# A change to a kernel

A Trainium2 kernel in Tile for eight cores. Each change is traced through the code before it is run; then its result is given, and at the end why.

## The inputs

From the reference program:

~~~python
kernel_name = 'mk_conv_preact_d2_conv_nchw64_e1c7c7'
def setup_float32(seed: int = 0):
    np.random.seed(seed)
    _w = jnp.asarray
    def _rec_inputs():
        import jax
        import jax.numpy as jnp
        _gk = jax.random.key(0)
        x = -0.0006537 + 1.001 * jax.random.normal(jax.random.fold_in(_gk, 1), (4, 64, 96, 96), jnp.float32)
        return x
    x = _rec_inputs()
    def _L0_conv_setup():
        import jax, jax.numpy as jnp
        import numpy as np
        key = jax.random.key(0)
        ks = jax.random.split(key, 10)
        B, C, H, W = (4, 64, 96, 96)
        C8 = C // 8
        R = C // 16
        s = 0.05
        return {'x': jax.random.normal(ks[0], (B, C, H, W), dtype=jnp.float32), 'wq': jax.random.normal(ks[1], (C8, C), dtype=jnp.float32) * s, 'bq': jnp.zeros((C8,), dtype=jnp.float32), 'wk': jax.random.normal(ks[2], (C8, C), dtype=jnp.float32) * s, 'bk': jnp.zeros((C8,), dtype=jnp.float32), 'wv': jax.random.normal(ks[3], (C, C), dtype=jnp.float32) * s, 'bv': jnp.zeros((C,), dtype=jnp.float32), 'ca_w1': jax.random.normal(ks[4], (R, C), dtype=jnp.float32) * s, 'ca_w2': jax.random.normal(ks[5], (C, R), dtype=jnp.float32) * s}
    _L0_conv_all = _L0_conv_setup()
    _L0_conv_in = {k: v for k, v in _L0_conv_all.items() if k in ('wq', 'bq', 'wk', 'bk', 'wv', 'bv', 'ca_w1', 'ca_w2', )}
    del _L0_conv_all
    def _L1_conv_setup():
        import jax, jax.numpy as jnp
        import numpy as np
        key = jax.random.key(0)
        ks = jax.random.split(key, 5)
        B, C_in, C_out, H, W, k = (16, 64, 64, 256, 256, 16)
        scale = 1.0 / (C_in * C_out)
        return {'u': jax.random.normal(ks[0], (B, C_in, H, W), dtype=jnp.float32), 'W_pos_re': scale * jax.random.normal(ks[1], (C_in, C_out, k, k), dtype=jnp.float32), 'W_pos_im': scale * jax.random.normal(ks[2], (C_in, C_out, k, k), dtype=jnp.float32), 'W_neg_re': scale * jax.random.normal(ks[3], (C_in, C_out, k, k), dtype=jnp.float32), 'W_neg_im': scale * jax.random.normal(ks[4], (C_in, C_out, k, k), dtype=jnp.float32)}
    _L1_conv_all = _L1_conv_setup()
    _L1_conv_in = {k: v for k, v in _L1_conv_all.items() if k in ('W_pos_re', 'W_pos_im', 'W_neg_re', 'W_neg_im', )}
    del _L1_conv_all
    return {
        "x": x,
        "L0_conv_wq": _L0_conv_in["wq"],
        "L0_conv_bq": _L0_conv_in["bq"],
        "L0_conv_wk": _L0_conv_in["wk"],
        "L0_conv_bk": _L0_conv_in["bk"],
        "L0_conv_wv": _L0_conv_in["wv"],
        "L0_conv_bv": _L0_conv_in["bv"],
        "L0_conv_ca_w1": _L0_conv_in["ca_w1"],
        "L0_conv_ca_w2": _L0_conv_in["ca_w2"],
        "L1_conv_W_pos_re": _L1_conv_in["W_pos_re"],
        "L1_conv_W_pos_im": _L1_conv_in["W_pos_im"],
        "L1_conv_W_neg_re": _L1_conv_in["W_neg_re"],
        "L1_conv_W_neg_im": _L1_conv_in["W_neg_im"],
    }
def setup_inputs():
    return {k: jnp.asarray(v).astype(jnp.bfloat16) for k, v in setup_float32(0).items()}
~~~

## The kernel

This version passes the check below. Parts that the changes do not touch are left out, as marked.

~~~python
import numpy as np
import ml_dtypes
import concourse.bass as bass
from concourse import mybir
from concourse.kernels.custom_comms import mesh
AF = mybir.ActivationFunctionType
OP = mybir.AluOpType
AX = mybir.AxisListType
ET = mybir.EngineType
BF = mybir.dt.bfloat16
F32 = mybir.dt.float32
I32 = mybir.dt.int32
G8 = [list(range(8))]
NPIX = 9216
ROWS = 1152
EPS = 1e-5
# ... lines 17 to 19 left out
def _tables():
# ... lines 21 to 25 left out
    F = np.zeros((8, 128, 9, 8, 2, 64), np.float32)
    G = np.zeros((8, 2, 32, 2, 8, ROWS), np.float32)
    cw = np.where(kw == 0, 1.0, 2.0) / 96.0
    for r in range(8):
# ... lines 30 to 37 left out
        gs = (-s * cw[None, :, None]).transpose(1, 0, 2).reshape(32, 2, 8, ROWS)
        G[r, :, :, 0] = gc.transpose(1, 0, 2, 3)
        G[r, :, :, 1] = gs.transpose(1, 0, 2, 3)
    F = F.reshape(8, 128, 9 * 1024).astype(ml_dtypes.bfloat16)
    G = G.reshape(8, 128, 8 * ROWS).astype(ml_dtypes.bfloat16)
# ... lines 43 to 45 left out
    cst = np.concatenate([gm, 0.5 * fold, fold / NPIX, fold], axis=1).astype(np.float32)
    cb = np.zeros((8, 128, 256), np.float32)
    cb[:, :, 0:128] = np.eye(128)
    cb[0, :, 128] = 96.0
    return F, G, cst, cb.astype(ml_dtypes.bfloat16)
class Kern:
    def __init__(self, tc, ins, outs, pools):
        self.tc, self.nc, self.ins, self.out = tc, tc.nc, ins, outs[0]
        self.cp, self.xp, self.kp, self.sp, self.smp, self.attp, self.ep, self.accp, self.sidep = pools
        self.final = False
    def side(self, dt=F32):
        n = 512 if dt == F32 else 1024
        return self.sidep.tile([128, n], dt, name="side")
    def small(self, n, name, dt=F32, bufs=None):
        return self.smp.tile([128, n], dt, name=name)
    def inv_std(self, gm, ge2, tag):
        nc = self.nc
        nv = self.small(1, tag + "nv")
        nc.vector.scalar_tensor_tensor(nv[:], gm, gm, ge2, OP.mult, OP.subtract)
        n2 = self.small(1, tag + "n2")
        nc.vector.tensor_scalar(n2[:], nv[:], 0.0, EPS, OP.min, OP.subtract)
        sh = self.small(1, tag + "sh", I32)
        nc.vector.tensor_scalar(sh[:], n2[:].bitcast(I32), 1, None, OP.logical_shift_right)
        yi = self.small(1, tag + "yi", I32)
        nc.vector.tensor_scalar(yi[:], sh[:], -1.0, float(0x5F3759DF + 0x40000000), OP.mult, OP.add)
        y = yi[:].bitcast(F32)
        for k in range(2):
            a = self.small(1, f"{tag}a{k}")
            nc.vector.scalar_tensor_tensor(a[:], y, n2[:], y, OP.mult, OP.mult)
            b = self.small(1, f"{tag}b{k}")
            nc.vector.tensor_scalar(b[:], a[:], 0.5, 1.5, OP.mult, OP.add)
            y2 = self.small(1, f"{tag}y{k}")
            nc.vector.tensor_mul(y2[:], y, b[:])
            y = y2[:]
        return y
    def load_x(self, b, first):
        nc = self.nc
        xv = self.ins["x"][b].rearrange("c h w -> c (h w)")
        xt = self.xp.tile([128, 4608], BF, name="xt")
        xo = self.smp.tile([128, 576], BF, name="xo")
        np_ = 3 if first else 1
        w = 4608 // np_
        xh = xv.rearrange("c (h j) -> h c j", h=2)
        for k in range(np_):
            nc.sync.dma_start(out=xt[:, w * k : w * k + w], in_=xh[:, :, w * k : w * k + w])
        if first:
            self.pid_sp = nc.sync.partition_id()
        pid = self.pid_sp
        xa = xv[:, bass.ds(pid * ROWS, 1024)].rearrange("c (h j) -> h c j", h=2)
        xc = xv[:, bass.ds(pid * ROWS + 1024, 128)].rearrange("c (h j) -> h c j", h=2)
        nc.sync.dma_start(out=xo[:, 0:512], in_=xa)
        nc.sync.dma_start(out=xo[:, 512:576], in_=xc)
        return xt, xo
    def setup_dma(self):
        nc, cp, ins = self.nc, self.cp, self.ins
        F, G, cst, cb = _tables()
        self.Fd = nc.inline_tensor(F, name="tabF")
        self.Gd = nc.inline_tensor(G, name="tabG")
        cstd = nc.inline_tensor(cst, name="tabC")
        cbd = nc.inline_tensor(cb, name="tabB")
        self.cbd = cbd
        self.wn = cp.tile([128, 65], BF, name="wn")
        self.w2n = cp.tile([128, 4], BF, name="w2n")
# ... lines 109 to 122 stand in the diff
        q2.dma_start(out=self.wn[80:84, 0:64], in_=ins[pre + "ca_w1"][:, :])
        q2.dma_start(out=self.cst[:], in_=cstd[:, :])
        q2.dma_start(out=self.w2n[0:64, :], in_=ins[pre + "ca_w2"][:, :])
        q2.dma_start(out=self.w2n[64:128, :], in_=ins[pre + "ca_w2"][:, :])
    def late_dma(self):
        nc, cp, ins = self.nc, self.cp, self.ins
        self.F = cp.tile([128, 9, 1024], BF, name="F")
        self.G = cp.tile([128, 8, ROWS], BF, name="G")
        self.wm = cp.tile([128, 2, 64, 32], BF, name="wm")
        nc.sync.dma_start(out=self.cb[:, 128:256], in_=self.cbd[bass.ds(self.pid_sp, 1), :, 128:256].squeeze(0))
        for pn, s in enumerate(("pos", "neg")):
            for ri, t in enumerate(("re", "im")):
                nc.sync.dma_start(out=self.wm[64 * ri : 64 * ri + 64, pn], in_=ins[f"L1_conv_W_{s}_{t}"][:, :, :, :].rearrange("i o h w -> i o (h w)"))
        nc.sync.dma_start(out=self.F[:].rearrange("p a b -> p (a b)"), in_=self.Fd[bass.ds(self.pid_sp, 1), :, :].squeeze(0))
        nc.sync.dma_start(out=self.G[:].rearrange("p a b -> p (a b)"), in_=self.Gd[bass.ds(self.pid_sp, 1), :, :].squeeze(0))
    def setup_mem(self):
        nc, cp = self.nc, self.cp
        self.wvbd = cp.tile([128, 128], BF, name="wvbd")
        self.wk01 = cp.tile([128, 64], BF, name="wk01")
        self.wqrep = cp.tile([128, 256], BF, name="wqrep")
# ... lines 143 to 148 stand in the diff
            nc.gpsimd.memset(t[:], 0.0)
    def setup_w(self):
        nc = self.nc
        ident = self.cb[:, 0:128]
        self.ident = ident
        ps = self.ep.tile([128, 3072], BF, name="e")
        nc.tensor.transpose(ps[0:65, 0:84], self.wn[0:84, 0:65], ident[0:84, 0:84])
        nc.tensor.transpose(ps[64:128, 1024 : 1024 + 84], self.wn[0:84, 0:64], ident[0:84, 0:84], tile_position=(0, 64))
        nc.tensor.transpose(ps[0:4, 2048 : 2048 + 128], self.w2n[:, 0:4], ident)
        c = nc.vector.tensor_copy
        lo, hi = ps[0:65, 0:84], ps[64:128, 1024 : 1024 + 84]
        def rep3(out, src, n):
            c(out.rearrange("p (g o) -> p g o", g=n)[:, :, 0:8], src.unsqueeze(1).to_broadcast([src.shape[0], n, 8]))
        rep3(self.wqrep[0:64, 0:96], lo[0:64, 72:80], 3)
        rep3(self.wqrep[64:128, 128:224], hi[:, 72:80], 3)
        c(self.wk01[0:64, 0:8], lo[0:64, 64:72])
        c(self.wk01[64:128, 32:40], hi[:, 64:72])
# ... lines 166 to 171 stand in the diff
        c(self.w132[0:64, :], lo[0:64, 80:84])
        c(self.w232[:], ps[0:4, 2048 : 2048 + 128])
        yield
    def prep(self, b, st, first):
        nc = self.nc
        if first:
            xt, xo = self.x0
        else:
            xt, xo = self.load_x(b, False)
        st["xo"] = xo
        mv = self.small(2, "mv")
        if first:
            bst = self.sp.tile([128, 6, 6], F32, name="bst")
# ... lines 185 to 191 stand in the diff
            nc.scalar.activation(sink[:], xm, AF.Copy, scale=1.0 / 4608, accum_out=asq[:, 0:1])
            nc.scalar.activation(sink[:], xm, AF.Square, scale=4608**-0.5, accum_out=asq[:, 1:2])
            next(sw)
            for k in range(3):
                nc.vector.bn_stats(bst[:, 3 + k, :], xt[:, 3072 + 512 * k : 3584 + 512 * k])
# ... lines 197 to 238 stand in the diff
                nc.tensor.matmul(p[:, 0:512], lhsT=wq[:, 128 * k : 128 * k + 128], rhs=xo[:, 0:512], start=True, stop=True)
                o, i = qT[:, 512 * k : 512 * k + 512], p[:, 0:512]
            else:
                for h in range(2):
                    nc.tensor.matmul(p[:, 64 * h : 64 * h + 64], lhsT=wq[:, 128 * h : 128 * h + 128], rhs=xo[:, 512:576], start=True, stop=True)
                o, i = qT[:, 1024:1152], p[:, 0:128]
            yield
            nc.vector.tensor_scalar(o, i, kq[:, 1:2], None, OP.add)
# ... lines 247 to 252 stand in the diff
                nc.tensor.matmul(p[32 * g : 32 * g + 32, 0:512], lhsT=wk[:, 32 * h : 32 * h + 32], rhs=xt[:, c0 : c0 + 512], start=True, stop=True, tile_position=(0, 32 * g))
            yield
            nc.vector.tensor_scalar(kT[:, 512 * i : 512 * i + 512], p[0:96, 0:512], kq[0:96, 0:1], None, OP.add)
            yield
        def both(g):
            next(g)
            next(g)
        def vbias():
            wv = self.kp.tile([128, 128], BF, name="wv")
            nc.vector.tensor_scalar(wv[:], self.wvbd[:], r1, None, OP.mult)
            bxb = self.kp.tile([128, 128], F32, name="bxb")
            nc.vector.tensor_copy(bxb[0:65, :], bx[0:65, :].to_broadcast([65, 128]))
            yield
            p = self.side()
            nc.tensor.matmul(p[:, 0:64], lhsT=bxb[0:65, :], rhs=self.wv32[0:65, :], start=True, stop=True)
            vb = self.kp.tile([128, 64], F32, name="vb")
            nc.vector.tensor_copy(vb[:], p[:, 0:64])
            vst["wv"], vst["vb"] = wv, vb
            yield
        def vpiece(e, p=None):
            p = self.side() if p is None else p
            for k in range(4):
                jj = 4 * e + k
                nc.tensor.matmul(p[:, 128 * k : 128 * k + 128], lhsT=xt[:, 128 * jj : 128 * jj + 128], rhs=vst["wv"][:], start=True, stop=True)
            nc.vector.tensor_tensor(
                vT[:, 4 * e : 4 * e + 4].rearrange("p j h c -> p (j h) c"),
                p[:].rearrange("p (j c) -> p j c", c=64),
                vst["vb"][:].unsqueeze(1).to_broadcast([128, 8, 64]),
# ... lines 281 to 296 stand in the diff
            vpiece(6, self.accp.tile([128, 512], F32, name="acc"))
# ... lines 298 to 326 stand in the diff
        nc = self.nc
        e = self.ep.tile([128, 1536], F32, name="e")
        kT, qT = st["kT"], st["qT"]
        if c < 48:
            i, blk = c // 2, c % 2
            for g in range(3):
                r = slice(32 * g, 32 * g + 32)
                nc.tensor.matmul(e[:, 512 * g : 512 * g + 512], lhsT=kT[r, 128 * i : 128 * i + 128], rhs=qT[r, 512 * blk : 512 * blk + 512], start=True, stop=True, tile_position=(32 * g, 0))
        else:
            for i4 in range(4):
                i = 4 * (c - 48) + i4
                for g in range(3):
                    r = slice(32 * g, 32 * g + 32)
                    nc.tensor.matmul(e[:, 512 * g + 128 * i4 : 512 * g + 128 * i4 + 128], lhsT=kT[r, 128 * i : 128 * i + 128], rhs=qT[r, 1024:1152], start=True, stop=True, tile_position=(32 * g, 0))
        return e
    def act(self, e):
        att = self.attp.tile([128, 1536], BF, name="att")
        self.nc.scalar.activation(att[:], e[:], AF.Sigmoid)
        return att
    def av_pair(self, st, i, atts, gs):
        nc, acc, vT = self.nc, st["acc"], st["vT"]
        for g in gs:
            kt = 24 * g + i
            w = vT[:, kt % 36, kt // 36, :]
            for h in range(2):
                nc.tensor.matmul(acc[64 * h : 64 * h + 64, :], lhsT=w, rhs=atts[h][:, 512 * g : 512 * g + 512], start=(i == 0 and g == 0), stop=(i == 23 and g == 2), tile_position=(0, 64 * h))
    def av_c(self, st, cc, att):
        nc, acc, vT = self.nc, st["acc"], st["vT"]
        for i4 in range(4):
            for g in range(3):
                kt = 24 * g + 4 * cc + i4
                w = vT[:, kt % 36, kt // 36, :]
                o = 512 * g + 128 * i4
                for h in range(2):
                    nc.tensor.matmul(acc[64 * h : 64 * h + 64, 0:64], lhsT=w, rhs=att[:, o + 64 * h : o + 64 * h + 64], start=(cc == 0 and i4 == 0 and g == 0), stop=(cc == 5 and i4 == 3 and g == 2), tile_position=(0, 64 * h))
    def evac(self, st, lo, n):
        nc = self.nc
        if lo == 0:
            st["o"] = self.sp.tile([128, 576], BF, name="o")
            st["sa"] = self.small(4, "sa")
            st["sc"] = self.small(4, "sc")
        s = st["sa"] if lo == 0 else st["sc"]
        nc.vector.scalar_tensor_tensor(st["o"][:, lo : lo + n], st["xo"][:, lo : lo + n], st["r1"], st["acc"][:, 0:n], OP.mult, OP.add, accum_out=s[:, 0:1])
    def stats(self, st, lo, n):
        nc = self.nc
        s = st["sa"] if lo == 0 else st["sc"]
        o, x = st["o"][:, lo : lo + n], st["xo"][:, lo : lo + n]
        j = self.sp.tile([128, 512], BF, name="junk")
        cost = (0, 100 + n)
        nc.vector.scalar_tensor_tensor(j[:, 0:n], o, 1.0, o, OP.mult, OP.mult, accum_out=s[:, 1:2])
        yield cost
        nc.vector.scalar_tensor_tensor(j[:, 0:n], o, 1.0, x, OP.mult, OP.mult, accum_out=s[:, 2:3])
        yield cost
        nc.vector.reduce_max(s[:, 3:4], o, axis=AX.X)
        yield cost
    def trans(self, st, src, k, main, tail):
        nc, id_ = self.nc, self.ident
        TT = st["TT"]
        ps = self.side(BF)
        if main:
            for i in range(4):
                nc.tensor.transpose(ps[:, 128 * i : 128 * i + 128], src[:, 128 * i : 128 * i + 128], id_)
        if tail:
            for h in range(2):
                p = slice(64 * h, 64 * h + 64)
                nc.tensor.transpose(ps[p, 512:576], src[p, 512:576], id_[p, p], tile_position=(64 * h, 64 * h))
        if main:
            nc.vector.tensor_copy(TT[:, 0:8, k, :].rearrange("p (h i) c -> p i h c", h=2), ps[:, 0:512].rearrange("p (i h c) -> p i h c", h=2, c=64))
        if tail:
            nc.vector.tensor_copy(TT[:, 8, k, :], ps[:, 512:576])
    def tail(self, b, st):
        nc, tc = self.nc, self.tc
        TT = self.sp.tile([128, 9, 2, 64], BF, name="TT")
        st["TT"] = TT
        o, xo, r1, b1, gs = st["o"], st["xo"], st["r1"], st["b1"], st["gs"]
        self.trans(st, xo, 1, True, True)
        yield (350, 400, 1)
        self.trans(st, o, 0, True, False)
        yield (300, 300, 1)
        yield from self.stats(st, 0, 512)
        while "cdone" not in st:
            yield "idle"
        self.trans(st, o, 0, False, True)
        yield (100, 150, 1)
        for _ in self.stats(st, 512, 64):
            pass
        pay = self.sp.tile([128, 8, 68], F32, name="pay")
        payb = pay[:, :, 0:64].bitcast(BF)
        s4 = self.small(4, "s4")
        nc.vector.tensor_add(s4[:, 0:3], st["sa"][:, 0:3], st["sc"][:, 0:3])
        nc.vector.tensor_max(s4[:, 3:4], st["sa"][:, 3:4], st["sc"][:, 3:4])
        nc.vector.tensor_copy(pay[:, :, 64:68], s4[:].unsqueeze(1).to_broadcast([128, 8, 4]))
        yield (0, 900)
        for q in range(2):
            ps = self.side()
            for t in range(9):
                nc.tensor.matmul(ps[:], lhsT=TT[:, t].rearrange("p k c -> p (k c)"), rhs=self.F[:, t, 512 * q : 512 * q + 512], start=(t == 0), stop=(t == 8))
                if t % 2 == 1:
                    yield (530, 0, int(t == 1))
            nc.vector.tensor_copy(payb[:, 4 * q : 4 * q + 4, :], ps[:].rearrange("p (j k) -> p j k", k=128))
            yield (270, 600, 1)
        rec = self.sp.tile([128, 8, 68], F32, name="rec")
        recb = rec[:, :, 0:64].bitcast(BF)
        mesh.tile_mesh_alltoall_device(tc, rec[:], pay[:], replica_groups=G8)
        yield ("wait", 4)
        rst = rec[:, :, 64:68]
# ... lines 433 to 438 stand in the diff
        nc.vector.tensor_copy(m3[:], ps[:, 0:3])
        yield (60, 800, 1)
        am = self.small(2, "am")
        nc.vector.tensor_copy(am[0:64, 1:2], sg[64:128, 3:4])
        nc.vector.tensor_max(am[0:64, 1:2], am[0:64, 1:2], sg[0:64, 3:4])
# ... lines 444 to 449 stand in the diff
        hs = self.sp.tile([4, 1], F32, name="hs")
# ... lines 451 to 456 stand in the diff
        nc.vector.tensor_add(t1[:], mo[:, 0:1], m3[:, 0:1])
        nc.vector.scalar_tensor_tensor(mo[:, 1:2], t1[:], b1[:], m3[:, 1:2], OP.mult, OP.add)
        nc.vector.scalar_tensor_tensor(mo[:, 2:3], gs[:, 2:3], b1[:], m3[:, 2:3], OP.mult, OP.add)
        yield (0, 500)
        ps = self.side()
        nc.tensor.matmul(ps[:, 0:1], lhsT=self.w232[:], rhs=hs[:], start=True, stop=True)
        s = self.small(1, "s")
        nc.scalar.activation(s[:], ps[:, 0:1], AF.Sigmoid)
        yield (60, 0, 1)
        yield ("wait", 1)
        me = self.small(2, "me")
        nc.vector.scalar_tensor_tensor(me[:, 0:1], mo[:, 0:1], s[:], gs[:, 2:3], OP.mult, OP.add)
        t2 = self.small(1, "t2")
        nc.vector.scalar_tensor_tensor(t2[:], mo[:, 1:2], s[:], mo[:, 2:3], OP.mult, OP.add)
# ... lines 471 to 476 stand in the diff
        nc.vector.tensor_copy(g2[:], ps[:, 0:2])
        r2 = self.inv_std(g2[:, 0:1], g2[:, 1:2], "n2")
        yield (60, 2200, 1)
        sb1 = self.small(1, "sb1")
        nc.vector.tensor_mul(sb1[:], s[:], b1[:])
        gd = self.small(1, "gd")
        nc.vector.tensor_mul(gd[0:64, :], s[0:64, :], r2[0:64, :])
        nc.vector.tensor_copy(gd[64:128, :], r2[64:128, :])
        D = self.sp.tile([128, 128], BF, name="D")
        nc.vector.tensor_scalar(D[:], self.cst[:, 384:512], gd[:], None, OP.mult)
        dcv = self.small(1, "dcv")
        nc.vector.tensor_sub(dcv[:], sb1[:], g2[:, 0:1])
        nc.vector.tensor_mul(dcv[:], dcv[:], r2)
# ... lines 490 to 495 stand in the diff
            nc.tensor.matmul(ps[:, 0:128], lhsT=D[:], rhs=recb[:, r, :], start=False, stop=(r == 7))
        U = self.sp.tile([128, 64, 2], BF, name="U")
        nc.vector.tensor_copy(U[0:64].rearrange("p m k -> p k m"), ps[0:64, 0:128].rearrange("p (k m) -> p k m", m=64))
# ... lines 499 to 504 stand in the diff
            nc.tensor.matmul(ps[64 * par : 64 * par + 64, 2 * m2 : 2 * m2 + 2], lhsT=self.wm[:, m // 32, :, m % 32], rhs=U[:, m, :], start=True, stop=True, tile_position=(0, 64 * par))
            if m % 14 == 13:
                yield (500, 0, int(m == 13))
# ... lines 508 to 513 stand in the diff
            nc.tensor.transpose(ps[p, 0:64], vm[p, :], self.ident[p, p], tile_position=(64 * h, 64 * h))
        vh = self.sp.tile([128, 64], BF, name="vh")
        nc.vector.tensor_copy(vh[:], ps[:, 0:64])
        va = self.sp.tile([128, 8, 64], BF, name="va")
        mesh.tile_mesh_allgather_device(tc, va[:], vh[:], "R P F -> S P R F", replica_groups=G8)
        yield (80, 200, 1)
        base = self.sp.tile([128, 576], F32, name="base")
        nc.vector.scalar_tensor_tensor(base[:], o[:], s[:], xo[:], OP.mult, OP.add)
        yield (0, 700)
        yield ("wait", 3)
        fin = self.sp.tile([128, 576], BF, name="fin")
        ps = self.side()
        for r in range(8):
            for h in range(2):
                nc.tensor.matmul(ps[64 * h : 64 * h + 64, :], lhsT=va[:, r, :], rhs=self.G[:, r, 512 * h : 512 * h + 512], start=(r == 0), stop=(r == 7), tile_position=(0, 64 * h))
            if r % 2 == 1 and r < 7:
                yield (530, 0, int(r == 1))
        nc.vector.scalar_tensor_tensor(fin[:, 0:512], base[:, 0:512], sb1[:], ps[:], OP.add, OP.add)
        yield (530, 620, 1)
        ps = self.side()
        for r in range(8):
            for h in range(2):
                nc.tensor.matmul(ps[64 * h : 64 * h + 64, 0:64], lhsT=va[:, r, :], rhs=self.G[:, r, 1024 + 64 * h : 1088 + 64 * h], start=(r == 0), stop=(r == 7), tile_position=(0, 64 * h))
        nc.vector.scalar_tensor_tensor(fin[:, 512:576], base[:, 512:576], sb1[:], ps[:, 0:64], OP.add, OP.add)
        fa = self.sp.tile([128, 8, 576], BF, name="fa")
        mesh.tile_mesh_allgather_device(tc, fa[:], fin[:], "R P F -> S P R F", replica_groups=G8)
        yield (500, 150, 1)
        yield ("wait", 6)
        ov = self.out[b].rearrange("c h w -> c (h w)").rearrange("c (r j) -> c r j", r=8)
        q2 = nc.scalar if self.final else nc.sync
        for h in range(2):
            nc.sync.dma_start(out=ov[:, :, 512 * h : 512 * h + 512], in_=fa[64 * h : 64 * h + 64, :, 0:512])
            q2.dma_start(out=ov[:, :, 1024 + 64 * h : 1088 + 64 * h], in_=fa[64 * h : 64 * h + 64, :, 512:576])
        yield (0, 0)
    def run(self):
        self.setup_mem()
        self.setup_dma()
        self.x0 = self.load_x(0, True)
        self.late_dma()
        sts = [dict() for _ in range(4)]
        preps = [self.prep(b, sts[b], b == 0) for b in range(4)]
        def to_mark(g):
            for v in g:
                if v == "mark":
                    return
# ... lines 559 to 613 stand in the diff
                    es.append(self.echunk(sts[b + 1], c + 2 - 54))
                if pend:
                    self.av_pair(*pend)
                    pend = None
                if c < 48:
                    if c == 47:
                        self.av_pair(st, 23, (prev, att), (0, 1, 2))
                    elif c % 2:
                        self.av_pair(st, c // 2, (prev, att), (0, 1))
                        pend = (st, c // 2, (prev, att), (2,))
                    prev = att
                else:
                    self.av_c(st, c - 48, att)
                if c == 47:
                    self.evac(st, 0, 512)
                    st["acc"] = self.accp.tile([128, 512], F32, name="acc")
                    tq.append([self.tail(b, st), slot + 1])
                if c == 53:
                    self.evac(st, 512, 64)
                    st["cdone"] = True
                slot += 1
                side_work()
        self.final = True
        for ent in tq:
            for _ in ent[0]:
                pass
def kernel(tc, ins, outs):
    with (
        tc.sbuf_pool(name="cst", bufs=1) as cp,
        tc.sbuf_pool(name="xp", bufs=2) as xp,
        tc.sbuf_pool(name="kp", bufs=2) as kp,
        tc.sbuf_pool(name="sp", bufs=2) as sp,
        tc.sbuf_pool(name="smp", bufs=4) as smp,
        tc.sbuf_pool(name="attp", bufs=5) as attp,
        tc.psum_pool(name="ep", bufs=2) as ep,
        tc.psum_pool(name="accp", bufs=1) as accp,
        tc.psum_pool(name="sidep", bufs=1) as sidep,
    ):
        k = Kern(tc, ins, outs, (cp, xp, kp, sp, smp, attp, ep, accp, sidep))
        with tc.manual_schedule(engines={ET.PE, ET.Activation, ET.DVE, ET.SP}):
            k.run()
~~~

## The check

Each version is built for the chip and then run in the instruction-level simulator with its race detector on. The run must end, and the outputs must be finite and agree with the reference within bounds. A version can fail by a data race, a semaphore race, a deadlock, NaN or inf, wrong values, a read of memory that it has not written, or a refusal by the build. The simulator fills memory that was never written with NaN and refuses most reads of bytes that still belong to an earlier tile. Tile gives a tile its slot at its first write; tiles of one tag take their slots in the order in which the code first writes them, while other ready work may be reordered; a deadlock over slots is found when the kernel is built.

## Change 1, to the kernel above

~~~diff
--- before.py
+++ after.py
@@ -109,14 +109,17 @@
         self.cst = cp.tile([128, 512], F32, name="cst")
         self.cb = cp.tile([128, 256], BF, name="cb")
         self.epst = cp.tile([128, 2], F32, name="epst")
-        nc.gpsimd.memset(self.wn[:], 0.0)
-        nc.gpsimd.memset(self.epst[:, 0:1], EPS)
+        nc.vector.memset(self.wn[64:96, 64:65], 0.0)
+        nc.vector.memset(self.epst[:, 0:1], EPS)
+        self.bz = cp.tile([128, 1], F32, name="bz")
+        nc.gpsimd.memset(self.bz[:], 0.0)
+        nc.gpsimd.memset(self.bz[64:65, :], 1.0)
         pre = "L0_conv_"
         q, q2 = nc.scalar, nc.gpsimd
+        q.dma_start(out=self.cb[:, 0:128], in_=nc.inline_tensor(cb[0, :, 0:128], name="tabI")[:, :])
         q.dma_start(out=self.wn[0:64, 0:64], in_=ins[pre + "wv"][:, :])
         q.dma_start(out=self.wn[64:72, 0:64], in_=ins[pre + "wk"][:, :])
         q.dma_start(out=self.wn[72:80, 0:64], in_=ins[pre + "wq"][:, :])
-        q.dma_start(out=self.cb[:, 0:128], in_=nc.inline_tensor(cb[0, :, 0:128], name="tabI")[:, :])
         q2.dma_start(out=self.wn[64:72, 64:65], in_=ins[pre + "bk"][:].unsqueeze(1))
         q2.dma_start(out=self.wn[72:80, 64:65], in_=ins[pre + "bq"][:].unsqueeze(1))
         q2.dma_start(out=self.wn[0:64, 64:65], in_=ins[pre + "bv"][:].unsqueeze(1))
@@ -143,6 +146,7 @@
         self.wk32 = cp.tile([128, 128], F32, name="wk32")
         self.wq32 = cp.tile([128, 128], F32, name="wq32")
         self.wv32 = cp.tile([128, 64], F32, name="wv32")
+        self.kb0 = cp.tile([128, 2], F32, name="kb0")
         self.w132 = cp.tile([128, 4], F32, name="w132")
         self.w232 = cp.tile([4, 128], F32, name="w232")
         for t in (self.wvbd, self.wk01, self.wqrep, self.wk32, self.wq32):
@@ -166,6 +170,11 @@
         rep3(self.wk32[0:65, 0:96], lo[:, 64:72], 3)
         rep3(self.wq32[0:65, 0:96], lo[:, 72:80], 3)
         yield
+        ps2 = self.side()
+        nc.tensor.matmul(ps2[:, 0:1], lhsT=self.wk32[0:65, :], rhs=self.bz[0:65, :], start=True, stop=True)
+        nc.tensor.matmul(ps2[:, 1:2], lhsT=self.wq32[0:65, :], rhs=self.bz[0:65, :], start=True, stop=True)
+        c(self.kb0[:], ps2[:, 0:2])
+        yield
         c(self.wvbd[0:64, 0:64], lo[0:64, 0:64])
         c(self.wvbd[64:128, 64:128], hi[:, 0:64])
         c(self.wv32[0:65, :], lo[:, 0:64])
@@ -185,7 +194,7 @@
             asq = self.small(2, "asq")
             sink = self.sp.tile([128, 1536], BF, name="sink", bufs=1)
             sw = self.setup_w()
-            nc.scalar.activation(self.epst[:, 1:2], self.epst[:, 0:1], AF.Sigmoid)
+            nc.scalar.activation(self.epst[:, 1:2], self.epst[:, 0:1], AF.Sqrt)
             for k in range(3):
                 nc.vector.bn_stats(bst[:, k, :], xt[:, 512 * k : 512 * k + 512])
             xm = xt[:, 1536:3072]
@@ -197,42 +206,76 @@
         else:
             bst = self.sp.tile([128, 9, 6], F32, name="bst")
             for k in range(9):
+                yield ("by", -40 + k)
                 nc.vector.bn_stats(bst[:, k, :], xt[:, 512 * k : 512 * k + 512])
                 yield (0, 610)
+        if not first:
+            yield ("by", -29)
         nc.vector.bn_aggr(mv[:], bst[:].rearrange("p a b -> p (a b)"))
         nc.vector.scalar_tensor_tensor(mv[:, 1:2], mv[:, 0:1], mv[:, 0:1], mv[:, 1:2], OP.mult, OP.add)
         if first:
             nc.vector.scalar_tensor_tensor(mv[:], mv[:], 2.0 / 3, asq[:], OP.mult, OP.add)
-        yield (0, 500, 1)
-        ps = self.side()
-        nc.tensor.matmul(ps[:, 0:2], lhsT=self.cst[:, 0:128], rhs=mv[:], start=True, stop=True)
-        nc.tensor.matmul(ps[:, 2:4], lhsT=self.cst[:, 128:256], rhs=mv[:], start=True, stop=True)
+        yield (0, 500)
+        yield ("wait", 1)
+        if not first:
+            yield ("by", -26)
+        ps = self.side()
         gs = self.small(4, "gs")
-        nc.vector.tensor_copy(gs[:], ps[:, 0:4])
-        r1 = self.inv_std(gs[:, 0:1], gs[:, 1:2], "n1")
         b1 = self.small(1, "b1")
-        nc.vector.scalar_tensor_tensor(b1[:], gs[:, 0:1], -1.0, r1, OP.mult, OP.mult)
-        st["r1"], st["b1"], st["gs"] = r1, b1, gs
-        yield (100, 2200, 2)
+        mhl = self.small(1, "mhl", BF)
         bx = self.small(1, "bx")
         wq = self.kp.tile([128, 256], BF, name="wq")
+        wk = self.kp.tile([128, 64], BF, name="wk")
+        def late_stats():
+            nc.vector.tensor_copy(gs[:], ps[:, 0:4])
+            nc.vector.scalar_tensor_tensor(b1[:], gs[:, 0:1], -1.0, r1, OP.mult, OP.mult)
+            nc.vector.memset(bx[64:65, :], 1.0)
+            nc.vector.tensor_copy(bx[0:64, :], b1[0:64, :])
+            st["b1"], st["gs"] = b1, gs
+        nc.tensor.matmul(ps[:, 0:2], lhsT=self.cst[:, 0:128], rhs=mv[:], start=True, stop=True)
+        if first:
+            next(sw)
+            nv, n2, sd = (self.small(1, "n1" + k) for k in "vns")
+            nc.vector.tensor_copy(gs[:, 0:2], ps[:, 0:2])
+            nc.vector.scalar_tensor_tensor(nv[:], gs[:, 0:1], gs[:, 0:1], gs[:, 1:2], OP.mult, OP.subtract)
+            nc.vector.tensor_scalar(n2[:], nv[:], 0.0, -1.0, OP.min, OP.mult)
+            nc.scalar.activation(sd[:], n2[:], AF.Sqrt, bias=self.epst[:, 0:1])
+            nc.scalar.activation(self.epst[:, 1:2], self.epst[:, 0:1], AF.Sigmoid)
+            nc.vector.tensor_scalar(mhl[:], gs[:, 0:1], -1.0, None, OP.mult)
+            nc.vector.scalar_tensor_tensor(mhl[64:128, :], gs[64:128, 0:1], -1.0, mhl[64:128, :], OP.mult, OP.subtract)
+            rr = self.small(1, "n1r")
+            nc.vector.reciprocal(rr[:], sd[:])
+            r1 = rr[:]
+        else:
+            nc.tensor.matmul(ps[:, 2:4], lhsT=self.cst[:, 128:256], rhs=mv[:], start=True, stop=True)
+            nc.vector.tensor_copy(gs[:, 0:2], ps[:, 0:2])
+            nc.vector.tensor_scalar(mhl[:], gs[:, 0:1], -1.0, None, OP.mult)
+            nc.vector.scalar_tensor_tensor(mhl[64:128, :], gs[64:128, 0:1], -1.0, mhl[64:128, :], OP.mult, OP.subtract)
+            r1 = self.inv_std(gs[:, 0:1], gs[:, 1:2], "n1")
+            yield (100, 2400, 1)
+            yield ("wait", 1)
+            yield ("by", -22)
+        st["r1"] = r1
+        nc.vector.tensor_scalar(wk[:], self.wk01[:], r1, None, OP.mult)
         nc.vector.tensor_scalar(wq[:], self.wqrep[:], r1, None, OP.mult)
-        wk = self.kp.tile([128, 64], BF, name="wk")
-        nc.vector.tensor_scalar(wk[:], self.wk01[:], r1, None, OP.mult)
-        nc.vector.memset(bx[64:65, :], 1.0)
-        nc.vector.tensor_copy(bx[0:64, :], b1[0:64, :])
-        yield (0, 400, 1)
+        if not first:
+            late_stats()
+            yield (0, 700)
+            yield ("wait", 1)
+            yield ("by", -18)
         kq = self.small(2, "kqb")
         qT = self.kp.tile([128, ROWS], BF, name="qT")
         kT = self.kp.tile([96, 3072], BF, name="kT")
         vT = self.kp.tile([128, 36, 2, 64], BF, name="vT")
         st["qT"], st["kT"], st["vT"] = qT, kT, vT
         vst = {}
-        def biases():
-            ps = self.side()
-            nc.tensor.matmul(ps[:, 0:1], lhsT=self.wk32[0:65, :], rhs=bx[0:65, :], start=True, stop=True)
-            nc.tensor.matmul(ps[:, 1:2], lhsT=self.wq32[0:65, :], rhs=bx[0:65, :], start=True, stop=True)
-            nc.vector.tensor_copy(kq[:], ps[:, 0:2])
+        def biases(ps):
+            for h in range(2):
+                for g in range(4):
+                    nc.tensor.matmul(ps[32 * g : 32 * g + 32, 0:1], lhsT=wk[:, 32 * h : 32 * h + 32], rhs=mhl[:], start=(h == 0), stop=(h == 1), tile_position=(0, 32 * g))
+            for h in range(2):
+                nc.tensor.matmul(ps[:, 1:2], lhsT=wq[:, 128 * h : 128 * h + 128], rhs=mhl[:], start=(h == 0), stop=(h == 1))
+            nc.vector.tensor_add(kq[:], ps[:, 0:2], self.kb0[:])
         def qpiece(k, p=None):
             p = self.side() if p is None else p
             if k < 2:
@@ -247,6 +290,7 @@
             yield
         def kpiece(i, p=None):
             p = self.side() if p is None else p
+            self.k0p = p
             for g in range(3):
                 pos = 3072 * g + 512 * i
                 h, c0 = pos // 4608, pos % 4608
@@ -281,16 +325,24 @@
                 OP.add,
             )
         if first:
-            eb = self.ep.tile([128, 1536], F32, name="e")
-            q0, k0, q1 = qpiece(0, eb[:, 0:512]), kpiece(0, eb[:, 512:1024]), qpiece(1, eb[:, 1024:1536])
+            k0 = kpiece(0, self.sidep.tile([128, 512], F32, name="side"))
+            next(k0)
+            biases(self.ep.tile([128, 1536], F32, name="e"))
+            q0 = qpiece(0, self.accp.tile([128, 512], F32, name="acc"))
             next(q0)
-            next(k0)
-            biases()
+            q1 = qpiece(1, self.ep.tile([128, 1536], F32, name="e"))
             next(q1)
-            nc.scalar.activation(kT[:, 0:512], eb[0:96, 512:1024], AF.Identity, bias=kq[0:96, 0:1])
+            nc.scalar.activation(kT[:, 0:512], self.k0p[0:96, 0:512], AF.Identity, bias=kq[0:96, 0:1])
             next(q0)
             next(q1)
             yield "mark"
+            ps = self.side()
+            nc.tensor.matmul(ps[:, 2:4], lhsT=self.cst[:, 128:256], rhs=mv[:], start=True, stop=True)
+            nc.vector.tensor_copy(gs[:, 2:4], ps[:, 2:4])
+            nc.vector.scalar_tensor_tensor(b1[:], gs[:, 0:1], -1.0, r1, OP.mult, OP.mult)
+            nc.vector.memset(bx[64:65, :], 1.0)
+            nc.vector.tensor_copy(bx[0:64, :], b1[0:64, :])
+            st["b1"], st["gs"] = b1, gs
             next(sw)
             both(vbias())
             vpiece(0)
@@ -298,29 +350,39 @@
             vpiece(3)
             yield "mark"
         else:
-            biases()
+            biases(self.side())
             vb = vbias()
             next(vb)
-            yield (150, 450, 1)
+            yield (350, 450, 1)
+            yield ("wait", 1)
+            yield ("by", -14)
             next(vb)
             yield (150, 200, 1)
-            for g in (qpiece(0), kpiece(0), qpiece(1)):
+            for k, g in enumerate((qpiece(0), kpiece(0), qpiece(1))):
+                yield ("by", -8 + k)
                 both(g)
                 yield (270, 600, 1)
+        yield "ready"
         V = (290, 670, 1)
         K = (290, 600, 1)
-        for e in () if first else (0, 6, 3):
-            vpiece(e)
-            yield V
+        if not first:
+            for k, e in enumerate((0, 6, 3)):
+                yield ("by", k - 2)
+                vpiece(e)
+                yield V
         for i, es in ((1, (1, 7, 4)), (2, (2, 8, 5))):
+            yield ("by", 8 * i - 4)
             both(kpiece(i))
             yield K
-            for e in es:
+            for k, e in enumerate(es):
+                yield ("by", 8 * i - 2 + k)
                 vpiece(e)
                 yield V
         for i in (3, 4, 5):
+            yield ("by", 8 * i - 4)
             both(kpiece(i))
             yield K
+        yield ("by", 43)
         both(qpiece(2))
         yield (130, 200, 1)
     def echunk(self, st, c):
@@ -433,6 +495,8 @@
         sg = self.small(4, "sg")
         nc.vector.tensor_reduce(sg[:, 0:3], rst[:, :, 0:3].rearrange("p r k -> p k r"), axis=AX.X, op=OP.add)
         nc.vector.tensor_reduce(sg[:, 3:4], rst[:, :, 3:4].rearrange("p r k -> p k r"), axis=AX.X, op=OP.max)
+        yield (0, 200)
+        yield ("wait", 1)
         ps = self.side()
         nc.tensor.matmul(ps[:, 0:3], lhsT=self.cst[:, 256:384], rhs=sg[:, 0:3], start=True, stop=True)
         m3 = self.small(3, "m3")
@@ -444,6 +508,7 @@
         nc.vector.tensor_copy(am[0:64, 0:1], m3[0:64, 0:1])
         nc.vector.tensor_scalar(am[0:64, :], am[0:64, :], b1[0:64, :], None, OP.add)
         yield (0, 900)
+        yield ("wait", 1)
         ps = self.side()
         nc.tensor.matmul(ps[0:4, 0:2], lhsT=self.w132[0:64, :], rhs=am[0:64, :], start=True, stop=True)
         hr = self.sp.tile([4, 2], F32, name="hr")
@@ -451,6 +516,7 @@
         nc.vector.tensor_scalar(hr[:], ps[0:4, 0:2], 0.0, None, OP.max)
         nc.vector.tensor_add(hs[:], hr[:, 0:1], hr[:, 1:2])
         yield (60, 500, 1)
+        yield ("wait", 1)
         mo = self.small(3, "mo")
         nc.vector.tensor_add(mo[:, 0:1], m3[:, 0:1], b1[:])
         t1 = self.small(1, "t1")
@@ -471,6 +537,7 @@
         nc.vector.tensor_add(t2[:], t2[:], mo[:, 2:3])
         nc.vector.scalar_tensor_tensor(me[:, 1:2], t2[:], s[:], gs[:, 3:4], OP.mult, OP.add)
         yield (0, 800)
+        yield ("wait", 1)
         ps = self.side()
         nc.tensor.matmul(ps[:, 0:2], lhsT=self.cst[:, 0:128], rhs=me[:], start=True, stop=True)
         g2 = self.small(2, "g2")
@@ -490,6 +557,7 @@
         Dd = self.sp.tile([64, 128], BF, name="Dd")
         nc.vector.tensor_scalar(Dd[:], self.cst[0:64, 384:512], dcv[0:64, :], None, OP.mult)
         yield (0, 1000)
+        yield ("wait", 1)
         ps = self.side()
         nc.tensor.matmul(ps[:, 0:128], lhsT=Dd[:], rhs=self.cb[0:64, 128:256], start=True, stop=False)
         for r in range(8):
@@ -499,6 +567,7 @@
         nc.vector.tensor_scalar(U[64:128, :, 0], ps[64:128, 64:128], -1.0, None, OP.mult)
         nc.vector.tensor_copy(U[64:128, :, 1], ps[64:128, 0:64])
         yield (600, 600, 1)
+        yield ("wait", 1)
         ps = self.side()
         for m in range(64):
             m2, par = m // 2, m % 2
@@ -508,6 +577,7 @@
         vm = self.sp.tile([128, 64], BF, name="vm")
         nc.vector.tensor_copy(vm[:], ps[:, 0:64])
         yield (250, 200, 1)
+        yield ("wait", 1)
         ps = self.side(BF)
         for h in range(2):
             p = slice(64 * h, 64 * h + 64)
@@ -559,55 +629,80 @@
         to_mark(preps[0])
         es = [self.echunk(sts[0], 0), self.echunk(sts[0], 1)]
         to_mark(preps[0])
-        pq = [preps[0]]
+        pq = []
         tq = []
         slot = 0
         bank = [0, 0]
-        def drain_p():
-            while pq:
-                for _ in pq[0]:
-                    pass
-                pq.pop(0)
+        class Prep:
+            def __init__(self, gen, base):
+                self.gen, self.base, self.at, self.by, self.ready, self.done = gen, base, 0, 1 << 30, False, False
+                self.advance()
+            def advance(self):
+                for v in self.gen:
+                    if v == "ready":
+                        self.ready = True
+                    elif v[0] == "wait":
+                        self.at = slot + v[1]
+                    else:
+                        assert v[0] == "by", v
+                        self.by = self.base + v[1]
+                        return
+                self.done = self.ready = True
+            def step(self):
+                v = next(self.gen)
+                self.advance()
+                return v
+        def tnext():
+            for ent in list(tq):
+                while ent[1] <= slot:
+                    v = next(ent[0], "end")
+                    if v == "end":
+                        tq.remove(ent)
+                        break
+                    if v == "idle":
+                        ent[1] = slot + 1
+                    elif v[0] == "wait":
+                        ent[1] = slot + v[1]
+                    else:
+                        return v
+            return None
         def side_work():
             bank[0] = min(bank[0] + 580, 900)
             bank[1] = min(bank[1] + 1200, 1300)
             allocs = 0
-            while bank[0] > 0 and bank[1] > 0 and allocs < 1:
+            while True:
+                while pq and pq[0].done:
+                    pq.pop(0)
+                p = pq[0] if pq else None
                 v = None
-                for ent in list(tq):
-                    while ent[1] <= slot and v is None:
-                        v = next(ent[0], "end")
-                        if v == "end":
-                            tq.remove(ent)
-                            ent[1] = 1 << 30
-                            v = None
-                        elif v == "idle":
-                            ent[1] = slot + 1
-                            v = None
-                        elif v[0] == "wait":
-                            ent[1] = slot + v[1]
-                            v = None
-                    if v is not None:
-                        break
-                while v is None and pq:
-                    v = next(pq[0], None)
-                    if v is None:
-                        pq.pop(0)
+                if p and p.by <= slot:
+                    v = p.step()
+                elif bank[0] <= 0 or bank[1] <= 0 or allocs:
+                    return
+                else:
+                    if not (p and p.by <= slot + 2):
+                        v = tnext()
+                    if v is None and p and p.at <= slot:
+                        v = p.step()
                 if v is None:
                     return
                 bank[0] -= v[0]
                 bank[1] -= v[1]
                 allocs += v[2] if len(v) > 2 else 0
+        pq.append(Prep(preps[0], 0))
         for b in range(4):
             st = sts[b]
             if b < 3:
-                pq.append(preps[b + 1])
+                nxt = Prep(preps[b + 1], 54 * b + 54)
+                pq.append(nxt)
             st["acc"] = self.accp.tile([128, 512], F32, name="acc")
             prev = pend = None
             for c in range(54):
                 att = self.act(es.pop(0))
                 if c == 52 and b < 3:
-                    drain_p()
+                    for p in pq:
+                        while not (p.ready if p is nxt else p.done):
+                            p.step()
                 if c + 2 < 54:
                     es.append(self.echunk(st, c + 2))
                 elif b < 3:
~~~

### Trace

**Step 1. Hunks in order.**
- `setup_dma`: the memset of `wn` shrinks to `[64:96, 64:65]`. `epst` is set on VectorE. A new `bz` is 0 with row 64 at 1. The identity DMA moves first.
- `setup_mem`: `kb0` [128,2] F32 is added.
- `setup_w`: one more stage, with `ps2 = self.side()`, two matmuls and a copy to `kb0`.
- `prep`: the first batch uses `AF.Sqrt` plus `reciprocal`. `mhl` is BF. `biases(ps)` is rewritten. `qpiece`/`kpiece` get tiles from `sidep`, `ep` and `accp`. `gs[:, 2:4]` and `b1` move behind a mark. `("by", n)`, `("wait", 1)` and `"ready"` yields are added.
- `tail`: extra waits, all in front of a `side()`.
- `run`: class `Prep`, `tnext` and a new `side_work`.

**Step 2. Is any byte of `wn` read unwritten?** The transpose reads `wn[0:84, 0:65]`. Columns 0:64 come from four DMAs: rows 0:64, 64:72, 72:80 and 80:84. Column 64 comes from bv (0:64), bk (64:72) and bq (72:80). Rows 80:84 come from the memset of 64:96. Every byte has a writer. The DMAs into rows 64:80 overlap the memset and are ordered by Tile as write after write.

**Step 3. `bz` and `kb0`.** Row 64 of `wk32[0:65]` is the transposed bk, and `bz` selects it, so `kb0[:, 0]` is bk in each 32-column group and `kb0[:, 1]` is bq. Columns 96:128 of `wk32` and `wq32` are zero from `setup_mem`. The dtypes are F32 on both sides. The two outputs are separate columns with `start=True`. The second clears only has_written bits, not data, as the Trainium skill's PSUM page states, and nothing accumulates on the first column afterwards.

**Step 4. Generator counts.** `sw` now has three yields: after `wq32`, after `kb0`, and at the end. The printed `next(sw)` calls are one after Square, one after the `cst` matmul and one after the mark. Three match three. `self.ident` is set by the first.

**Step 5. Bias arithmetic.** `mhl` = bf16(-mean). Rows 64:128 become `(-mean) - mhl`, the rounding residue. For h=0, `wk[:, 0:32]` has nonzero rows only in 0:64, so it takes the high part. For h=1, `wk[:, 32:64]` has rows 64:128 and takes the residue. The sum is -mean·r1·wk, the former value. Four quadrants hold open groups in one bank, and the skill's PSUM page calls groups in different quadrants independent. The `wq` pair starts after these are complete. Rows 96:128 of `kq[:, 0]` are nonzero but only `kq[0:96, 0:1]` is used. `wq` columns 96:128 are zero. The bf16 operands match `wk` and `wq`, so the product is legal.

**Step 6. The first-batch root.** `nv` = mean² − E2, `n2` = −min(nv, 0), and Sqrt adds `epst[:, 0:1]` = 1e-5. This is the same quantity as `inv_std`, and `reciprocal` runs on VectorE. `epst` is written before either activation. The names `n1v`, `n1n`, `n1s` and `n1r` do not clash with `n1nv` and the rest.

**Step 7. Side slot around `ps2`.** `ps = self.side()` is written by the `cst` matmul. Then `next(sw)` writes `ps2` of the same one-slot tag, and only later does `tensor_copy(gs[:, 0:2], ps[:, 0:2])` read `ps`. Does this close a cycle? The matmul into `ps2` needs `ps` released, which needs the `gs` copy. That copy depends only on the first matmul. On VectorE it stands behind `c(self.kb0[:], ps2[:, 0:2])`. If VectorE issues in strictly written order there is a cycle. If the ready `gs` copy may pass the blocked one, there is none, because tag order restricts first writes alone. `manual_schedule(engines={... ET.DVE ...})` is the open point, and no printed line defines it.

**Step 8. Slots of `e`.** Tile 1 belongs to `setup_w` and is read until the third `next(sw)`. Tile 2 serves `biases` and tile 3 serves q1, after the `kq` add has freed tile 2. Chunk 0 takes the slot of tile 3. Chunk 1 needs tile 1 released by the copies into `wvbd`, `wv32`, `w132` and `w232`. Those copies now stand behind `tensor_copy(gs[:, 2:4], ...)`, whose matmul is written after chunk 1 on TensorE. This is the same kind of inversion, and again it is harmless only if ready work may pass. The `gs[:, 2:4]` matmul depends on `cst`, `mv` and the side slot, which `k0p` frees after the ScalarE read into `kT`.

**Step 9. `side` held across yields in `tail`.** The F loop yields after t=1 with `ps` open. A `Prep` with `by <= slot` can then run `both(kpiece(i))`, which wants the side slot. Formerly the tail went first until its copy. The remaining F matmuls do not depend on the new tile, so this stands or falls with steps 7 and 8. No data cycle exists in any of the three.

**Step 10. Protocol of `Prep`.** Each step yields a cost, then `advance` sees "ready", "wait" or "by". For k=8 of `bn_stats`, (0,610) is followed by ("by",-29). After (0,500) come wait and by -26, after (100,2400,1) wait and by -22, after (0,700) wait and by -18, after (350,450,1) wait and by -14, and after (150,200,1) by -8. The third q/k piece is followed by "ready" and by -2. The last (130,200,1) ends the generator and sets done. For batch 0, `advance` reads "ready", then ("by",4). No assert fires.

**Step 11. Are pieces written before use?** Chunk c is built at c-2. kpiece(1) by 4 serves chunk 8, built at c=6. kpiece(5) by 36 serves chunk 40, built at c=38. qpiece(2) by 43 serves chunk 48, built at c=46. vpieces 1, 7 and 4 by 6, 7 and 8 serve i=4, whose `av_pair` runs at c=9. vpieces 0, 6 and 3 of the next batch by base-2 to base come before `av_pair` at base+1. At c=52 the next prep is stepped to ready and older ones to done, so `kT`, `qT` and `vb` exist for chunk 0.

**Step 12. Late names.** `st["b1"]` and `st["gs"]` are first read by `tail` at c=47, and both are set before the second mark or in `late_stats`. `bx` is read in `vbias` after its writes on either path. `st["r1"]` is set before `evac`. `load_x` now runs when `Prep` is made. For batch 2 it reuses the slot of `xt` 0, whose last readers were traced by c=52 of batch 0.

**Step 13. Weighing.** Values, coverage, generator protocol and deadlines all close. The one serious risk is D: steps 7 to 9 invert side or `e` use against written order, a deadlock at build if the manual schedule admits no passing. By the stated rule only first writes of a tag keep order and ready work may move, and all three inversions then resolve. The riskiest new access is `ps2` beside `ps`, closed by `tensor_copy(gs[:, 0:2], ps[:, 0:2])` needing nothing from `ps2`. The forecast is a narrow pass.

Verdict before the run: it passes the check (chance of passing: 56 in 100).

### Result

The version deadlocked.

~~~text
concourse.bass_interp.DeadlockException: Deadlock detected!
Tile side_211 (needed by I-212, InstMatmult from kernel.py::174) is waiting for a slot of tag 'side' (without tag= or offset=, a tile's tag is its name) of pool 'sidep' (bufs=1); all of that tag's slots are held by side_203.
Tile xt_1237 (needed by I-1239, InstDMACopy from kernel.py::90) is waiting for a slot of tag 'xt' (without tag= or offset=, a tile's tag is its name) of pool 'xp' (bufs=2); all of that tag's slots are held by xt_158, xt_301.
If the tiles on a line above must be live at the same time, raise bufs= for their tag or give some of them another tag.
Core 0, ins I-213, InstMatmult from kernel.py::175 deadlocked waiting for instruction I-212, InstMatmult from kernel.py::174 to start in instruction I-213
Core 0, ins I-214, InstTensorCopy from kernel.py::176 deadlocked waiting for instruction I-213, InstMatmult from kernel.py::175 to complete in instruction I-214
Core 0, ins I-214, InstTensorCopy from kernel.py::176 deadlocked waiting for instruction I-212, InstMatmult from kernel.py::174 to complete in instruction I-214
Core 0, ins I-218, InstTensorCopy from kernel.py::239 deadlocked waiting for instruction I-214, InstTensorCopy from kernel.py::176 to start in instruction I-218
Core 0, ins I-219, InstTensorScalarPtr from kernel.py::240 deadlocked waiting for instruction I-218, InstTensorCopy from kernel.py::239 to complete in instruction I-219
Core 0, ins I-220, InstTensorScalarPtr from kernel.py::241 deadlocked waiting for instruction I-219, InstTensorScalarPtr from kernel.py::240 to complete in instruction I-220
Core 0, ins I-221, InstActivation from kernel.py::242 deadlocked waiting for instruction I-220, InstTensorScalarPtr from kernel.py::241 to complete in instruction I-221
Core 0, ins I-222, InstActivation from kernel.py::243 deadlocked waiting for instruction I-221, InstActivation from kernel.py::242 to start in instruction I-222
[cut]
~~~

## Trying a fix

Step 7 found it: `side_203` is `ps`, `side_211` is `ps2`, and I-218, the `gs` copy, waits for I-214 to start. VectorE keeps written order. Steps 8 and 9 then bind too, and `late_stats` keeps `ps` across yields. All four need release before reuse.

~~~diff
--- before.py
+++ after.py
@@ -228,5 +228,4 @@
         wk = self.kp.tile([128, 64], BF, name="wk")
         def late_stats():
-            nc.vector.tensor_copy(gs[:], ps[:, 0:4])
             nc.vector.scalar_tensor_tensor(b1[:], gs[:, 0:1], -1.0, r1, OP.mult, OP.mult)
             nc.vector.memset(bx[64:65, :], 1.0)
@@ -235,5 +234,4 @@
         nc.tensor.matmul(ps[:, 0:2], lhsT=self.cst[:, 0:128], rhs=mv[:], start=True, stop=True)
         if first:
-            next(sw)
             nv, n2, sd = (self.small(1, "n1" + k) for k in "vns")
             nc.vector.tensor_copy(gs[:, 0:2], ps[:, 0:2])
@@ -244,4 +242,5 @@
             nc.vector.tensor_scalar(mhl[:], gs[:, 0:1], -1.0, None, OP.mult)
             nc.vector.scalar_tensor_tensor(mhl[64:128, :], gs[64:128, 0:1], -1.0, mhl[64:128, :], OP.mult, OP.subtract)
+            next(sw)
             rr = self.small(1, "n1r")
             nc.vector.reciprocal(rr[:], sd[:])
@@ -249,5 +248,5 @@
         else:
             nc.tensor.matmul(ps[:, 2:4], lhsT=self.cst[:, 128:256], rhs=mv[:], start=True, stop=True)
-            nc.vector.tensor_copy(gs[:, 0:2], ps[:, 0:2])
+            nc.vector.tensor_copy(gs[:], ps[:, 0:4])
             nc.vector.tensor_scalar(mhl[:], gs[:, 0:1], -1.0, None, OP.mult)
             nc.vector.scalar_tensor_tensor(mhl[64:128, :], gs[64:128, 0:1], -1.0, mhl[64:128, :], OP.mult, OP.subtract)
@@ -337,4 +336,5 @@
             next(q1)
             yield "mark"
+            next(sw)
             ps = self.side()
             nc.tensor.matmul(ps[:, 2:4], lhsT=self.cst[:, 128:256], rhs=mv[:], start=True, stop=True)
@@ -344,5 +344,4 @@
             nc.vector.tensor_copy(bx[0:64, :], b1[0:64, :])
             st["b1"], st["gs"] = b1, gs
-            next(sw)
             both(vbias())
             vpiece(0)
@@ -485,5 +484,5 @@
                 nc.tensor.matmul(ps[:], lhsT=TT[:, t].rearrange("p k c -> p (k c)"), rhs=self.F[:, t, 512 * q : 512 * q + 512], start=(t == 0), stop=(t == 8))
                 if t % 2 == 1:
-                    yield (530, 0, int(t == 1))
+                    yield (530, 0, int(t == 1), True)
             nc.vector.tensor_copy(payb[:, 4 * q : 4 * q + 4, :], ps[:].rearrange("p (j k) -> p j k", k=128))
             yield (270, 600, 1)
@@ -574,5 +573,5 @@
             nc.tensor.matmul(ps[64 * par : 64 * par + 64, 2 * m2 : 2 * m2 + 2], lhsT=self.wm[:, m // 32, :, m % 32], rhs=U[:, m, :], start=True, stop=True, tile_position=(0, 64 * par))
             if m % 14 == 13:
-                yield (500, 0, int(m == 13))
+                yield (500, 0, int(m == 13), True)
         vm = self.sp.tile([128, 64], BF, name="vm")
         nc.vector.tensor_copy(vm[:], ps[:, 0:64])
@@ -598,5 +597,5 @@
                 nc.tensor.matmul(ps[64 * h : 64 * h + 64, :], lhsT=va[:, r, :], rhs=self.G[:, r, 512 * h : 512 * h + 512], start=(r == 0), stop=(r == 7), tile_position=(0, 64 * h))
             if r % 2 == 1 and r < 7:
-                yield (530, 0, int(r == 1))
+                yield (530, 0, int(r == 1), True)
         nc.vector.scalar_tensor_tensor(fin[:, 0:512], base[:, 0:512], sb1[:], ps[:], OP.add, OP.add)
         yield (530, 620, 1)
@@ -634,4 +633,5 @@
         slot = 0
         bank = [0, 0]
+        hold = []
         class Prep:
             def __init__(self, gen, base):
@@ -654,5 +654,5 @@
                 return v
         def tnext():
-            for ent in list(tq):
+            for ent in hold or list(tq):
                 while ent[1] <= slot:
                     v = next(ent[0], "end")
@@ -665,4 +665,5 @@
                         ent[1] = slot + v[1]
                     else:
+                        hold[:] = [ent] if len(v) > 3 else []
                         return v
             return None
@@ -677,9 +678,9 @@
                 v = None
                 if p and p.by <= slot:
-                    v = p.step()
+                    v = tnext() if hold else p.step()
                 elif bank[0] <= 0 or bank[1] <= 0 or allocs:
                     return
                 else:
-                    if not (p and p.by <= slot + 2):
+                    if hold or not (p and p.by <= slot + 2):
                         v = tnext()
                     if v is None and p and p.at <= slot:
@@ -701,4 +702,6 @@
                 att = self.act(es.pop(0))
                 if c == 52 and b < 3:
+                    while hold:
+                        tnext()
                     for p in pq:
                         while not (p.ready if p is nxt else p.done):
@@ -729,4 +732,6 @@
                 slot += 1
                 side_work()
+        while hold:
+            tnext()
         self.final = True
         for ent in tq:
~~~

Each `side` tile is now read out before another is written: `gs` is copied before `ps2`, and `hold` lets only the tail with an open accumulation go on until its copy. The third `next(sw)` frees the first `e` tile without needing a later matmul. New risks are a tail pushed past its budget, a left-out line that keeps `side` open, and a fault that the early deadlock hid. The printed orders close, so a pass is likely. Chance of passing: 81 in 100.

The patched version passed the check.

The run shows that neither `side` nor `e` blocks the patched version; the patched version was not run on a chip. It cures the fault and keeps the change, giving up that `kb0` comes early and that due prep pieces cut into open accumulations. "Steps 8 and 9 then bind too" and "All four need release before reuse" are false of step 8: chunk 1 can take chunk 0's slot after its Sigmoid. No hunk was tested alone.

## Why change 1 failed

The deciding rule is that VectorE, like TensorE, keeps its written order here, as `tc.manual_schedule(engines={ET.PE, ET.Activation, ET.DVE, ET.SP})` asks and, for VectorE, the "to start" edge of I-218 on I-214 in the message confirms. So the last read of a one-slot tile has to be written before anything on its engine that needs the next tile. Before the change, `nc.vector.tensor_copy(gs[:], ps[:, 0:4])` stood ahead of any further `self.side()`.

On a chip. The build stops while the instructions are being ordered, so no program exists and nothing reaches a chip.

The trace in hindsight. Step 7 wrote out the cycle, then step 13 dismissed it: "ready work may move, and all three inversions then resolve". That was assumed although `manual_schedule` lists `ET.DVE` and `ET.PE`. The freedom to reorder does not cover engines scheduled by hand.

Step 9's inversion does not resolve either, for the same reason. A `both(kpiece(i))` that falls between two F pieces puts a matmul for a new `side` tile on TensorE ahead of the remaining F matmuls of the open one. That would be a second cycle (not run separately). Nor does it need `by <= slot`: when `by` is within two slots, `side_work` passes over the open tail and may step the prep. The patched version closes both paths with `hold`.

Step 8's inversion is harmless, but not by reordering: chunk 1 can take chunk 0's slot after its Sigmoid, which depends on nothing behind chunk 1. Moving the third `next(sw)` in the patched version was therefore not needed.

Step 1 says that the extra waits in `tail` all stand in front of a `side()`; the one before `mo = self.small(3, "mo")` does not, which has no part in the fault. Step 12 names `late_stats` only for what it sets; no step noticed that it reads `ps[:, 0:4]` after `yield (100, 2400, 1)`. A tail piece can claim `side` in between and put its own copy ahead on VectorE (not run separately). The patched version moves that read before the yield.

To carry over. When a change adds a tile of a one-slot tag under `manual_schedule`, check that the last read of the previous tile, and every instruction that this read waits for, is written before any instruction on its own engine that depends on the new tile. Check too that no yield lets other code claim the tag while a tile is open.
